# A change to a kernel

A Trainium2 kernel in raw Bass for eight cores. Each change is traced through the code before it is run; then its result is given, and at the end why.

## The inputs

From the reference program:

~~~python
kernel_name = 'mk_prb_d1_jaxref_1024_896dfb'
def setup_inputs(seed: int = 0):
    np.random.seed(seed)
    _w = jnp.asarray
    def _L0_attn_setup():
        import jax, jax.numpy as jnp
        import numpy as np
        D_MODEL = 1024
        B, S = (4, 4096)
        def _linear_scan(x_scan, a):
            def combine(l, r):
                al, xl = l
                ar, xr = r
                return (al * ar, ar * xl + xr)
            _, h = jax.lax.associative_scan(combine, (a, x_scan), axis=1)
            return h
        key = jax.random.key(seed)
        ks = jax.random.split(key, 4)
        scale = 1.0 / np.sqrt(D_MODEL)
        return {'x': jax.random.normal(ks[0], (B, S, D_MODEL), dtype=jnp.float32), 'Wg': jax.random.normal(ks[1], (D_MODEL, D_MODEL), dtype=jnp.float32) * scale, 'bg': jnp.zeros((D_MODEL,), dtype=jnp.float32), 'Wv': jax.random.normal(ks[2], (D_MODEL, D_MODEL), dtype=jnp.float32) * scale, 'bv': jnp.zeros((D_MODEL,), dtype=jnp.float32), 'Wd': jax.random.normal(ks[3], (D_MODEL, D_MODEL), dtype=jnp.float32) * scale, 'bd': jnp.ones((D_MODEL,), dtype=jnp.float32)}
    _L0_attn_in = _L0_attn_setup()
    def _L0_ffn_setup():
        import jax, jax.numpy as jnp
        import numpy as np
        HIDDEN = 1024
        INNER = 4096
        def _weight_quant(w):
            scale = 1.0 / jnp.clip(jnp.mean(jnp.abs(w)), 1e-05)
            wq = jnp.clip(jnp.round(w * scale), -1.0, 1.0) / scale
            return w + jax.lax.stop_gradient(wq - w)
        def _act_quant(x):
            scale = 127.0 / jnp.clip(jnp.max(jnp.abs(x), axis=-1, keepdims=True), 1e-05)
            xq = jnp.clip(jnp.round(x * scale), -128.0, 127.0) / scale
            return x + jax.lax.stop_gradient(xq - x)
        def _bitlinear(x, w):
            return jnp.einsum('bsi,oi->bso', _act_quant(x), _weight_quant(w))
        key = jax.random.key(seed)
        k0, k1, k2, k3 = jax.random.split(key, 4)
        x = jax.random.normal(k0, (4, 2048, HIDDEN), dtype=jnp.float32)
        w_gate = jax.random.normal(k1, (INNER, HIDDEN), dtype=jnp.float32) / np.sqrt(HIDDEN)
        w_up = jax.random.normal(k2, (INNER, HIDDEN), dtype=jnp.float32) / np.sqrt(HIDDEN)
        w_down = jax.random.normal(k3, (HIDDEN, INNER), dtype=jnp.float32) / np.sqrt(INNER)
        return {'x': x, 'w_gate': w_gate, 'w_up': w_up, 'w_down': w_down}
    _L0_ffn_in = _L0_ffn_setup()
    _d = {
        "L0_attn_x": _L0_attn_in["x"],
        "L0_attn_Wg": _L0_attn_in["Wg"],
        "L0_attn_bg": _L0_attn_in["bg"],
        "L0_attn_Wv": _L0_attn_in["Wv"],
        "L0_attn_bv": _L0_attn_in["bv"],
        "L0_attn_Wd": _L0_attn_in["Wd"],
        "L0_attn_bd": _L0_attn_in["bd"],
        "L0_ffn_w_gate": _L0_ffn_in["w_gate"],
        "L0_ffn_w_up": _L0_ffn_in["w_up"],
        "L0_ffn_w_down": _L0_ffn_in["w_down"],
    }
    _x0 = _d["L0_attn_x"]
    _d["L0_attn_x"] = jax.random.normal(jax.random.fold_in(jax.random.key(seed), 1), (8, 4096, 1024), dtype=_x0.dtype)
    del _x0
    return _d
~~~

## The kernel

This version passes the check below. Parts that the changes do not touch are left out, as marked.

~~~python
import numpy as np
import concourse.bass as bass
import concourse.mybir as mybir
from concourse.bass_utils import run_bass_kernel_spmd
from contextlib import ExitStack
F32 = mybir.dt.float32
BF16 = mybir.dt.bfloat16
FP8 = mybir.dt.float8e4
I32 = mybir.dt.int32
AF = mybir.ActivationFunctionType
OP = mybir.AluOpType
AX = mybir.AxisListType
MAGIC = 12582912.0
RSQRT_SEED = 1597463007.0
T_TOK = 4096
D = 1024
INNER = 4096
TB = 512
NB = T_TOK // TB
NT = T_TOK // 128
EPS = 1e-5
SB0 = 16512
A0 = SB0
B0 = A0 + 32768
C0 = B0 + 32768
D0 = C0 + 32768
E0 = D0 + 65536
# ... lines 28 to 32 left out
class Line:
    def __init__(self, sem):
        self.sem = sem
        self.code = []
        self.passed = {}
    def need(self, toks):
        for tok in toks:
            if tok is None:
                continue
            sem, val = tok
            if self.passed.get(sem.name, 0) < val:
                self.passed[sem.name] = val
                self.code.append(lambda e, _s=sem, _v=val: e.wait_ge(_s.h, _v))
    def do(self, build, *toks):
        self.need(toks)
        sem = self.sem
        sem.n += 1
        self.code.append(lambda e, _b=build, _s=sem: _b(e).then_inc(_s.h, 1))
        return (sem, sem.n)
    def plain(self, build, *toks):
        self.need(toks)
        self.code.append(lambda e, _b=build: _b(e))
    def dma(self, sem, build, *toks):
        self.need(toks)
        sem.n += 16
        self.code.append(lambda e, _b=build, _s=sem: _b(e).then_inc(_s.h, 16))
        return (sem, sem.n)
# ... lines 60 to 62 left out
def build_program():
    nc = bass.Bass("TRN2", target_bir_lowering=False)
    d_x = nc.dram_tensor("x", [T_TOK, D], F32, kind="ExternalInput").ap()
    d_xT = nc.dram_tensor("xT", [NB, 8, 128, TB], F32, kind="ExternalInput").ap()
    d_wa = nc.dram_tensor("wattn", [24, 128, 1024], F32, kind="ExternalInput").ap()
    d_w = [nc.dram_tensor(n, [16, 128, 2048], F32, kind="ExternalInput").ap()
           for n in ("wgate", "wup", "wdown")]
    d_bias = nc.dram_tensor("biasT", [128, 24], F32, kind="ExternalInput").ap()
    d_cst = nc.dram_tensor("consts", [128, 4], F32, kind="ExternalInput").ap()
    d_ones = nc.dram_tensor("ones", [128, 128], F32, kind="ExternalInput").ap()
    d_out = nc.dram_tensor("out", [NB, 8, 128, TB], F32, kind="ExternalOutput").ap()
    d_dp = nc.dram_tensor("scr_dp", [NB, 4, 128], F32, kind="Internal").ap()
    d_hT = nc.dram_tensor("scr_hT", [NB, 8, 128, TB], F32, kind="Internal").ap()
    es = ExitStack()
    def at(name, shape, dt, off):
        return nc.alloc_sbuf_tensor_at(name, shape, dt, offset=off)
    with es:
# ... lines 80 to 89 stand in the diff
        o = E0
        xs_off = [o, o + 4096]
        o += 8192
        tr = [at(f"tr{j}", [128, 1024], BF16, o + j * 2048) for j in range(3)]
        o += 6144
        xqT_off = o
        xqT = [at(f"xqT{j}", [128, 8, 128], BF16, o + j * 2048) for j in range(2)]
# ... lines 97 to 102 stand in the diff
        o += 2048
        H_off = o
        H = at("H", [128, INNER], F32, o)
        o += 16384
        xin = [at("xin0", [128, D], F32, xs_off[0]), at("xin1", [128, D], F32, xs_off[1]),
               at("xin2", [128, D], F32, H_off + 8192), at("xin3", [128, D], F32, H_off + 12288)]
# ... lines 109 to 114 stand in the diff
            sm["o"] += -(-cols * 4 // 32) * 32
            return t
        ones = small("ones_sb", 128)
        dps = small("dps", NT)
        bias = small("bias", 24)
        cst = small("cst", 4)
        carry = small("carry", 8)
        mv = at("mv", [128, NT, 2], F32, sm["o"])
        sm["o"] += NT * 8
        rstd = small("rstd", NT)
        bn = at("bn", [128, 4, 12], F32, sm["o"])
        sm["o"] += 192
        ve = small("ve", 4)
        n1 = small("n1", 4)
# ... lines 129 to 135 stand in the diff
        pb = [nc.alloc_psum_tensor(f"pb{j}", [128, 512], F32) for j in range(8)]
        sems = {}
        def sem(name):
            s = Sem(name)
            s.h = es.enter_context(nc.semaphore(name))
            sems[name] = s
            return s
        G = sem("G")
        pe, dve, act = Line(sem("PE_s")), Line(sem("DVE_s")), Line(sem("ACT_s"))
# ... lines 145 to 152 stand in the diff
        XT = [sem(f"XT{j}") for j in range(2)]
        OS = [sem(f"OS{j}") for j in range(2)]
        DP, BC = sem("DP"), sem("BC")
        C_MAGIC = cst[:, 0:1]
        C_NMAGIC1 = cst[:, 1:2]
        for dst, src in ((cst, d_cst), (bias, d_bias), (ones, d_ones)):
            act.dma(G, lambda e, o=dst, i=src: e.dma_start(out=o[:], in_=i))
        consts_in = (G, G.n)
        ring = {"n": 0, "free": [None, None, None]}
        def turn(fill, out_ap, *out_free):
            j = ring["n"] % 3
            ring["n"] += 1
            full = fill(tr[j], ring["free"][j])
            tok = sp.dma(TR[j], lambda e, o=out_ap, i=tr[j]: e.dma_start_transpose(o, i[:]),
                         full, *out_free)
            ring["free"][j] = tok
            return tok
# ... lines 170 to 173 left out
        def load_x(i, j):
            x_full[i] = sp.dma(XL[j], lambda e, o=xin[j], i_=d_x[i * 128:(i + 1) * 128, :]:
                               e.dma_start(out=o[:], in_=i_), x_free[j])
        bn_done = {}
        def stats(i, j):
            t = i % 4
            a = dve.do(lambda e, o=bn[:, t, 0:6], i_=xin[j][:, 0:512]: e.bn_stats(o, i_), x_full[i])
            b = dve.do(lambda e, o=bn[:, t, 6:12], i_=xin[j][:, 512:1024]: e.bn_stats(o, i_))
            bn_done[i] = dve.do(lambda e, o=mv[:, i, :], i_=bn[:, t, :]: e.bn_aggr(o, i_), a, b)
        rstd_done = {}
        def newton(b):
# ... lines 185 to 187 left out
            t = dve.do(lambda e: e.tensor_scalar(ve[:], var4, EPS, None, OP.add), bn_done[4 * b + 3])
            t = dve.do(lambda e: e.tensor_scalar(n1[:].bitcast(I32), ve[:].bitcast(I32), 1, None, OP.logical_shift_right), t)
            t = dve.do(lambda e: e.tensor_scalar(yi, n1[:].bitcast(I32), -1.0, RSQRT_SEED, OP.mult, OP.add), t)
            for _ in range(3):
                t = dve.do(lambda e: e.tensor_tensor(n1[:], y, y, OP.mult), t)
                t = dve.do(lambda e: e.scalar_tensor_tensor(n2[:], n1[:], -0.5, ve[:], OP.mult, OP.mult), t)
                t = dve.do(lambda e: e.scalar_tensor_tensor(y, n2[:], 1.5, y, OP.add, OP.mult), t)
            rstd_done[b] = t
        def norm(i, j):
            b, t = divmod(i, 4)
            def fill(tile, free):
                tok = dve.do(lambda e, o=tile, i_=xin[j], m=mv[:, i, 0:1], r=rstd[:, i:i + 1]:
                             e.tensor_scalar(o[:], i_[:], m, r, OP.subtract, OP.mult),
                             rstd_done[b], free)
                x_free[j] = tok
                return tok
            tok = turn(fill, xnT[b % 2][:, :, t * 128:(t + 1) * 128], xnT_free.get(b - 2))
            xnT_full.setdefault(b, []).append(tok)
        wa_full = {}
        wa_free = {}
        wa_cast = {}
        def load_wa(t):
            wa_full[t] = sp.dma(WL[t % 8], lambda e, o=wa_stage[t % 8], i_=d_wa[t]:
                                e.dma_start(out=o[:], in_=i_), wa_free.get(t - 8))
        def cast_wa(t):
            m, mat = divmod(t, 3)
            dst, src = Wa[:, t * 1024:(t + 1) * 1024], wa_stage[t % 8]
            if mat == 0 or (mat == 2 and m % 2):
                tok = act.do(lambda e: e.activation(dst, src[:], AF.Copy, bias=0.0, scale=1.0), wa_full[t])
            else:
# ... lines 218 to 267 stand in the diff
        def mean_bcast(mat, tok):
            return pe.do(lambda e, r=wsc[:, 8 * mat + 5:8 * mat + 6]:
                         e.matmul(pb[7][:, 0:1], ones[:], r, start=True, stop=True), tok, misc_free["t"])
        def mean_scales(mat, tok):
            c = 8 * mat
            col = [wsc[:, c + k:c + k + 1] for k in range(6)]
            t = dve.do(lambda e: e.tensor_scalar(col[4], pb[7][:, 0:1], 1.0 / (D * INNER), EPS, OP.mult, OP.max), tok)
            misc_free["t"] = t
            t = dve.do(lambda e: e.reciprocal(col[0], col[4]), t)
            t = dve.do(lambda e: e.reciprocal(col[1], col[0]), t)
            t = dve.do(lambda e: e.tensor_scalar(col[2], col[1], 0.5, None, OP.mult), t)
            sc_done[mat] = dve.do(lambda e: e.tensor_scalar(col[3], col[1], -0.5, None, OP.mult), t)
# ... lines 280 to 301 stand in the diff
            j = i % 2
            def fill(tile, free):
                tok = dve.do(lambda e, o=tile: e.tensor_scalar(o[:], xin[j][:], -MAGIC, None, OP.add),
# ... lines 305 to 311 stand in the diff
        n_wa = {"n": 0}
        def load_wa_to(n):
            while n_wa["n"] < min(n, 24):
                load_wa(n_wa["n"])
                n_wa["n"] += 1
        load_wa_to(8)
        act.need([consts_in])
        pe.need([consts_in])
        t0 = dve.do(lambda e: e.memset(carry[:], 0.0))
        carry_tok = [t0] * 8
        for j in range(4):
            stats(j, j)
        newton(0)
        for j in range(4):
            norm(j, j)
        for t in range(6):
            cast_wa(t)
        bank_free = [None] * 8
        h_free = [None] * 4
# ... lines 331 to 353 stand in the diff
                    for j in range(4):
                        load_x(4 + j, j)
# ... lines 356 to 363 stand in the diff
                        pe.need([wa_cast[t]])
                    for k in range(8):
                        def mm(e, l=Wa[:, t * 1024 + k * 128:t * 1024 + (k + 1) * 128],
                               r=xnT[b % 2][:, k, :], o=bank[:], k=k):
                            return e.matmul(o, l, r, start=(k == 0), stop=(k == 7))
                        if k < 7:
                            pe.plain(mm)
                        else:
                            toks.append(pe.do(mm))
                if m == 7:
# ... lines 374 to 386 stand in the diff
                d2 = dve.do(lambda e, o=hx[hj], a=sd[p], i=sg[p], c=carry[:, m:m + 1]:
                            e.tensor_tensor_scan(o[:], a[:], i[:], c, OP.mult, OP.add),
                            a4, d1, h_free[hj], carry_tok[m])
                scan_done[s] = d2
                carry_tok[m] = dve.do(lambda e, o=carry[:, m:m + 1], i=hx[hj][:, TB - 1:TB]:
                                      e.tensor_copy(o, i), d2)
                h_free[hj] = h_stored[(b, m)] = sp.dma(
                    HS[hj], lambda e, o=d_hT[b, m], i=hx[hj]: e.dma_start(out=o, in_=i[:]), carry_tok[m])
# ... lines 395 to 402 left out
                    if m - late == 2:
                        newton(n)
                    if m - late in (2, 3):
                        for j in (2 * (m - late) - 4, 2 * (m - late) - 3):
                            norm(4 * n + j, j)
                if m - late == 4 and b + 2 < NB:
                    for j in range(4):
                        load_x(4 * (b + 2) + j, j)
# ... lines 411 to 467 stand in the diff
                       dp_done[4 * b + 3], sc_done[2])
            dp_stored[b] = pool.dma(DP, lambda e: e.dma_start(out=d_dp[b].rearrange("t p -> p t"), in_=dps[:, cols],
                                                              allow_slow_non_contiguous=True), t)
# ... lines 471 to 482 stand in the diff
            t1 = sp.dma(HL[j], lambda e: e.dma_start(out=hx[j][:], in_=d_hT[b, m]), hx_free[j], h_stored[(b, m)])
            t2 = sp.dma(XT[j], lambda e: e.dma_start(out=xt[j][:], in_=d_xT[b, m]), xt_free[j])
            hx_full[g] = (t1, t2)
        def down(g, bank):
            b, m = divmod(g, 8)
            j = g % 2
            pe.need([bank_free[bank]])
            if m == 0:
                pe.need(qT_full[b])
            if g < 8:
                pe.need([wq_done[2][2 * m], wq_done[2][2 * m + 1]])
            for c in range(32):
                def mm(e, l=Wq[2][:, (m * 32 + c) * 128:(m * 32 + c + 1) * 128], r=qT[b % 2][:, c, :],
                       o=pb[bank][:], c=c):
                    return e.matmul(o, l, r, start=(c == 0), stop=(c == 31))
                if c < 31:
                    pe.plain(mm)
                else:
                    down_done[(b, m)] = pe.do(mm)
            a = dve.do(lambda e: e.tensor_tensor(hx[j][:], hx[j][:], xt[j][:], OP.add), *hx_full[g])
            t = dve.do(lambda e: e.tensor_tensor(xt[j][:], pb[bank][:], bc[:], OP.mult),
                       down_done[(b, m)], bc_tok["full"], a)
            bank_free[bank] = t
            bc_tok["free"] = t
            t = dve.do(lambda e: e.tensor_tensor(hx[j][:], hx[j][:], xt[j][:], OP.add), t)
            xt_free[j] = t
# ... lines 509 to 613 stand in the diff
            quant_turn(i, pc)
        down(54, 6)
        down(55, 0)
        down_scale_in(NB - 1)
        for m in range(8):
            down(56 + m, (1, 2, 3, 4, 5, 6, 0, 1)[m])
        for j in range(2):
            sp.need([(OS[j], OS[j].n)])
        block = es.enter_context(nc.Block())
        @block.sync
        def _(e):
            sp.run(e)
        @block.gpsimd
        def _(e):
            pool.run(e)
        @block.vector
        def _(e):
            dve.run(e)
        @block.scalar
        def _(e):
            act.run(e)
        @block.tensor
        def _(e):
# ... lines 637 to 639 left out
def kernel(L0_attn_x, L0_attn_Wg, L0_attn_bg, L0_attn_Wv, L0_attn_bv,
# ... lines 641 to 646 left out
    bias = np.concatenate([np.asarray(v, f).reshape(8, 128).T for v in (L0_attn_bg, L0_attn_bv, L0_attn_bd)], axis=1)
# ... lines 648 to 653 left out
    cst[:, 0] = MAGIC
    cst[:, 1] = -(MAGIC - 1.0)
    common = dict(wattn=wa, wgate=gate_up(L0_ffn_w_gate), wup=gate_up(L0_ffn_w_up), wdown=wd,
                  biasT=np.ascontiguousarray(bias), consts=cst, ones=np.ones((128, 128), f))
# ... lines 658 to 661 left out
    for b in range(B):
        xT = np.ascontiguousarray(x[b].reshape(NB, TB, 8, 128).transpose(0, 2, 3, 1))
        in_maps.append(dict(x=np.ascontiguousarray(x[b]), xT=xT, **common))
# ... lines 665 to 667 left out
~~~

## The check

Each version is built for the chip and then run in the instruction-level simulator with its race detector on. The run must end, and the outputs must be finite and agree with the reference within bounds. A version can fail by a data race, a semaphore race, a deadlock, NaN or inf, wrong values, a read of memory that it has not written, or a refusal by the build. The simulator fills memory that was never written with NaN and refuses most reads of bytes that still belong to an earlier tile.

## Change 1, to the kernel above

~~~diff
--- before.py
+++ after.py
@@ -80,10 +80,6 @@
         Wq = [at("Wgq", [128, 16384 * 2], FP8, A0), at("Wuq", [128, 16384 * 2], FP8, B0),
               at("Wdq", [128, 16384 * 2], FP8, C0)]
         wa_stage = [at(f"wast{j}", [128, 1024], F32, C0 + j * 4096) for j in range(8)]
-        wq_stage = [at(f"wqst{j}", [128, 2048], F32, C0 + j * 8192) for j in range(4)]
-        wq_stage16 = [at(f"wqsh{j}", [128, 2048], BF16, C0 + j * 8192) for j in range(4)]
-        wd_stage = [at(f"wdst{j}", [128, 2048], F32, D0 + 32768 + j * 8192) for j in range(4)]
-        wd_stage16 = [at(f"wdsh{j}", [128, 2048], BF16, D0 + 32768 + j * 8192) for j in range(4)]
         Wa = at("Wa", [128, 24 * 1024], BF16, D0)
         xnT = [at(f"xnT{j}", [128, 8, TB], BF16, D0 + 49152 + j * 8192) for j in range(2)]
         qT = [at(f"qT{j}", [128, 32, TB], BF16, D0 + j * 32768) for j in range(2)]
@@ -97,6 +93,7 @@
         o += 4096
         hx = [at(f"hx{j}", [128, TB], F32, o + j * 2048) for j in range(4)]
         xt = hx[2:4]
+        hx_off = o
         o += 8192
         bc_off = o
         bc = at("bc", [128, TB], F32, o)
@@ -109,6 +106,14 @@
         sg = [at("sg0", [128, TB], F32, H_off), at("sg1", [128, TB], F32, H_off + 2048)]
         th = [at("th0", [128, TB], F32, H_off + 4096), at("th1", [128, TB], F32, xqT_off + 2048)]
         sd = [at("sd0", [128, TB], F32, H_off + 6144), at("sd1", [128, TB], F32, bc_off)]
+        slot_at = [C0 + j * 8192 for j in range(4)] + [B0 + j * 8192 for j in range(4)]
+        slot_at += [hx_off, hx_off, hx_off + 4096]
+        slot_cols = [2048] * 9 + [1024] * 2
+        slot32 = [at(f"slot{j}", [128, n], F32, a) for j, (a, n) in enumerate(zip(slot_at, slot_cols))]
+        slot16 = [at(f"sloth{j}", [128, n], BF16, a) for j, (a, n) in enumerate(zip(slot_at, slot_cols))]
+        junk = [at("junk0", [128, 2048], FP8, xqT_off), at("junk1", [128, 2048], FP8, bc_off)]
+        Hb = [H, at("H1", [128, INNER], F32, D0 + 32768), at("H2", [128, INNER], F32, D0 + 49152)]
+        xqT.append(at("xqT2", [128, 8, 128], BF16, hx_off + 4096))
         sm = {"o": o}
         def small(name, cols, dt=F32):
             t = at(name, [128, cols], dt, sm["o"])
@@ -129,7 +134,7 @@
         n2 = small("n2", 4)
         acc = small("acc", 48)
         wsc = small("wsc", 24)
-        dx = small("dx", 4)
+        dx = small("dx", 8)
         q_s = small("q_s", 16)
         dpall = small("dpall", NT)
         assert sm["o"] <= 229344, sm["o"]
@@ -145,8 +150,7 @@
         sp, pool = Line(None), Line(None)
         XL = [sem(f"XL{j}") for j in range(4)]
         WL = [sem(f"WL{j}") for j in range(8)]
-        UL = [sem(f"UL{j}") for j in range(4)]
-        DL = [sem(f"DL{j}") for j in range(4)]
+        UL = [sem(f"UL{j}") for j in range(11)]
         TR = [sem(f"TR{j}") for j in range(3)]
         HS = [sem(f"HS{j}") for j in range(4)]
         HL = [sem(f"HL{j}") for j in range(2)]
@@ -218,50 +222,105 @@
                 tok = dve.do(lambda e: e.tensor_copy(dst, src[:]), wa_full[t])
             wa_free[t] = tok
             wa_cast[t] = tok
-        visits = [(0, 0, u) for u in range(16)] + [(1, 0, u) for u in range(16)]
-        visits += [(0, 1, u) for u in range(16)] + [(1, 1, u) for u in range(16)]
-        visits += [(2, 0, u) for u in range(16)]
-        n_c = len(visits)
-        visits += [(2, 1, u) for u in range(16)]
+        plan = []
+        def put(mat, second, u, slot, load=True, keep=False, half=None):
+            c0, n = (u * 2048, 2048) if half is None else (u * 2048 + half * 1024, 1024)
+            plan.append((mat, second, c0, n, slot, load, keep))
+        for u in range(16):
+            put(0, 0, u, u % 8, keep=u >= 10)
+        put(1, 0, 4, 0)
+        put(1, 0, 5, 1)
+        for u in range(10, 16):
+            put(0, 1, u, u - 8, load=False)
+        for u in range(10):
+            put(0, 1, u, u % 8)
+        for u in range(6, 16):
+            put(1, 0, u, (2, 3, 4, 5, 6, 7, 4, 5, 6, 7)[u - 6])
+        for u in range(4):
+            put(1, 0, u, u, keep=True)
+        for u in range(16):
+            put(1, 1, u, u % 4, load=u >= 4)
+        for u in range(2, 16):
+            put(2, 0, u, (u - 2) % 4)
+        put(2, 0, 0, 2, keep=True)
+        put(2, 0, 1, 3, keep=True)
+        for u in range(8):
+            put(2, 1, u, 2 + u % 2, load=u >= 2)
+        for u in range(8, 12):
+            put(2, 1, u, 8 if u % 2 == 0 else 3)
+        for u in range(12, 16):
+            put(2, 1, u, 9, half=0)
+            put(2, 1, u, 10, half=1)
+        n_p1 = [max(v for v, p in enumerate(plan) if p[0] == mat and not p[1]) + 1 for mat in range(3)]
         v_full = {}
         v_done = {}
+        slot_free = {}
         sc_done = {}
         wq_done = {0: {}, 1: {}, 2: {}}
         abs_done = {}
-        def stage_of(v):
-            return (wq_stage[v % 4], wq_stage16[v % 4], UL[v % 4]) if v < n_c else \
-                (wd_stage[v % 4], wd_stage16[v % 4], DL[v % 4])
-        def load_visit(v, *toks):
-            mat, _, u = visits[v]
-            buf, _, s = stage_of(v)
-            free = v_done.get(v - 4) if v != n_c and (v < n_c or v >= n_c + 4) else None
-            v_full[v] = sp.dma(s, lambda e: e.dma_start(out=buf[:], in_=d_w[mat][u]), free, *toks)
+        junk_done = [None, None]
+        nv = {"load": 0, "done": 0}
+        def load_visit(v):
+            mat, second, c0, n, slot, _, _ = plan[v]
+            u, off = divmod(c0, 2048)
+            v_full[v] = sp.dma(UL[slot], lambda e, o=slot32[slot], i=d_w[mat][u][:, off:off + n]:
+                               e.dma_start(out=o[:], in_=i), *slot_free.get(slot, ()))
+        def loads(last):
+            while nv["load"] < min(last, len(plan)):
+                v = nv["load"]
+                slot = plan[v][4]
+                busy = [w for w in range(nv["done"], v) if plan[w][4] == slot or (slot > 8 and plan[w][4] == 8)]
+                if plan[v][5]:
+                    if busy:
+                        return
+                    load_visit(v)
+                nv["load"] += 1
         def visit(v):
-            mat, second, u = visits[v]
-            buf, half, _ = stage_of(v)
+            mat, second, c0, n, slot, _, keep = plan[v]
+            buf, half = slot32[slot], slot16[slot]
+            full = v_full[max(w for w in v_full if plan[w][4] == slot and w <= v)]
             c = 8 * mat
+            u = c0 // 2048
             if not second:
-                tok = act.do(lambda e, a=acc[:, mat * 16 + u:mat * 16 + u + 1]:
-                             e.activation(buf[:], buf[:], AF.Abs, bias=0.0, scale=1.0, accum_out=a), v_full[v])
-                v_done[v] = tok
+                col = acc[:, mat * 16 + u:mat * 16 + u + 1]
+                out = junk[mat // 2][:] if keep else buf[:]
+                if keep:
+                    tok = act.do(lambda e: e.activation(out, buf[:], AF.Abs, bias=0.0, scale=1.0, accum_out=col,
+                                                        saturate=False), full, last_scan["t"] if mat == 2 else None)
+                    junk_done[mat // 2] = tok
+                else:
+                    tok = act.do(lambda e: e.activation(out, buf[:], AF.Abs, bias=0.0, scale=1.0, accum_out=col), full)
+                slot_free[slot] = [tok]
                 abs_done[mat] = tok
                 return
-            dst = Wq[mat][:, u * 2048:(u + 1) * 2048]
-            if u % 2 == 0:
+            dst = Wq[mat][:, c0:c0 + n]
+            over = slot_free.get(u // 4, ()) if mat == 2 and u // 4 != slot else ()
+            if v % 2 == 0:
                 tok = dve.do(lambda e, s=wsc[:, c + 3:c + 4]:
                              e.tensor_scalar(dst, buf[:], s, None, OP.is_lt, saturate=False),
-                             v_full[v], sc_done[mat])
+                             full, sc_done[mat], *over)
                 tok = dve.do(lambda e, s=wsc[:, c + 2:c + 3]:
                              e.scalar_tensor_tensor(dst, buf[:], s, dst, OP.is_gt, OP.subtract, saturate=False), tok)
             else:
                 tok = act.do(lambda e, s=wsc[:, c:c + 1]:
                              e.activation(buf[:], buf[:], AF.Identity, bias=C_MAGIC, scale=s),
-                             v_full[v], sc_done[mat])
+                             full, sc_done[mat])
                 tok = act.do(lambda e: e.activation(half[:], buf[:], AF.Relu, bias=C_NMAGIC1, scale=1.0), tok)
-                tok = dve.do(lambda e: e.tensor_scalar(dst, half[:], 2.0, -1.0, OP.min, OP.add, saturate=False), tok)
-            v_done[v] = tok
+                tok = dve.do(lambda e: e.tensor_scalar(dst, half[:], 2.0, -1.0, OP.min, OP.add, saturate=False),
+                             tok, *over)
+            slot_free[slot] = [tok]
+            if slot > 8:
+                slot_free[8] = [tok]
+            if slot == 8:
+                slot_free[9] = slot_free[10] = [tok]
             wq_done[mat][u] = tok
+        def visits_to(n):
+            while nv["done"] < n:
+                loads(nv["done"] + 1)
+                visit(nv["done"])
+                nv["done"] += 1
         misc_free = {"t": None}
+        last_scan = {"t": None}
         def mean_sum(mat):
             return dve.do(lambda e, o=wsc[:, 8 * mat + 5:8 * mat + 6], i=acc[:, mat * 16:mat * 16 + 16]:
                           e.tensor_reduce(o, i, AX.X, OP.add), abs_done[mat])
@@ -280,22 +339,23 @@
         xq_full = {}
         xq_scale = {}
         xqT_free = {}
+        def xq_slot(i):
+            return i if i < 3 else (i - 3) % 2
         def ffn_x1(i):
-            j = i % 2
-            x = xin[j]
-            s = [q_s[:, k:k + 1] for k in range(4)]
+            x = xin[i % 2]
             t = dve.do(lambda e, m=mv[:, i, 0:1], r=rstd[:, i:i + 1]:
                        e.tensor_scalar(x[:], x[:], m, r, OP.subtract, OP.mult), x_full[i])
-            t = dve.do(lambda e: e.tensor_reduce(s[0], x[:], AX.X, OP.max, apply_absolute_value=True), t)
-            t = dve.do(lambda e: e.tensor_scalar(s[1], s[0], EPS, None, OP.max), t)
-            t2 = dve.do(lambda e: e.reciprocal(s[2], s[1]), t)
-            ts = dve.do(lambda e: e.tensor_scalar(s[3], s[2], 127.0, None, OP.mult), t2)
-            xq_scale[i] = dve.do(lambda e, o=dx[:, 2 * j:2 * j + 1], w=wsc[:, 1:2]:
-                                 e.tensor_scalar(o, s[1], 1.0 / 127.0, w, OP.mult, OP.mult),
-                                 sc_done[0], silu_done.get(i - 2))
-            xq_scale[i] = dve.do(lambda e, o=dx[:, 2 * j + 1:2 * j + 2], w=wsc[:, 9:10]:
-                                 e.tensor_scalar(o, s[1], 1.0 / 127.0, w, OP.mult, OP.mult), sc_done[1])
-            xq_round[i] = act.do(lambda e: e.activation(x[:], x[:], AF.Identity, bias=C_MAGIC, scale=s[3]), ts)
+            t = dve.do(lambda e: e.tensor_reduce(q_s[:, 0:1], x[:], AX.X, OP.max, apply_absolute_value=True), t)
+            xq_max[i] = dve.do(lambda e: e.tensor_scalar(q_s[:, 1:2], q_s[:, 0:1], EPS, 1.0 / 127.0, OP.max, OP.mult), t)
+            ts = dve.do(lambda e: e.reciprocal(q_s[:, 2:3], q_s[:, 1:2]), xq_max[i])
+            xq_round[i] = act.do(lambda e: e.activation(x[:], x[:], AF.Identity, bias=C_MAGIC, scale=q_s[:, 2:3]), ts)
+        def ffn_dx(i):
+            j = 2 * (i % 4)
+            dve.do(lambda e, o=dx[:, j:j + 1], w=wsc[:, 1:2]: e.tensor_scalar(o, q_s[:, 1:2], w, None, OP.mult),
+                   xq_max[i], sc_done[0], silu_done.get(i - 4))
+            xq_scale[i] = dve.do(lambda e, o=dx[:, j + 1:j + 2], w=wsc[:, 9:10]:
+                                 e.tensor_scalar(o, q_s[:, 1:2], w, None, OP.mult), sc_done[1])
+        xq_max = {}
         xq_round = {}
         silu_done = {}
         def ffn_x2(i):
@@ -305,7 +365,14 @@
                              xq_round[i], free)
                 x_free[j] = tok
                 return tok
-            xq_full[i] = turn(fill, xqT[j][:], xqT_free.get(i - 2) if i > 1 else scan_done.get(63))
+            free = {0: junk_done[0], 1: last_scan["t"], 2: last_scan["t"]}.get(i)
+            if i == 2:
+                free2 = h_stored[(7, 6)]
+            else:
+                free2 = xqT_free.get(i - 3 if i < 5 else i - 2)
+            xq_full[i] = turn(fill, xqT[xq_slot(i)][:], free, free2)
+            if i + 2 < NT:
+                load_x(i + 2, j)
         load_x_order = [(0, j) for j in range(4)]
         for i, j in load_x_order:
             load_x(j, j)
@@ -331,23 +398,11 @@
         h_stored = {}
         scan_done = {}
         step_rel = {}
-        nv = {"load": 0, "done": 0}
-        def loads_to(n):
-            while nv["load"] < min(n, n_c):
-                v = nv["load"]
-                load_visit(v, *([wa_free[16 + 2 * v], wa_free[17 + 2 * v]] if v < 4 else []))
-                nv["load"] += 1
-        def visits_to(n):
-            while nv["done"] < min(n, n_c):
-                loads_to(nv["done"] + 1)
-                visit(nv["done"])
-                nv["done"] += 1
-                loads_to(nv["done"] + 4)
         mean_tok = {}
         for b in range(NB):
             for m in range(8):
                 s = 8 * b + m
-                base = 3 * (s % 2)
+                bk = [(3 * s + mat) % 7 for mat in range(3)]
                 if b == 0:
                     load_wa_to(8 + 3 * (m + 1))
                 if b == 0 and m == 1:
@@ -356,8 +411,8 @@
                 toks = []
                 for mat in range(3):
                     t = 3 * m + mat
-                    bank = pb[base + mat]
-                    pe.need([bank_free[base + mat]])
+                    bank = pb[bk[mat]]
+                    pe.need([bank_free[bk[mat]]])
                     if m == 0 and mat == 0:
                         pe.need(xnT_full[b])
                     if b == 0:
@@ -374,13 +429,13 @@
                     xnT_free[b] = toks[2]
                 p = s % 2
                 fr = scan_done.get(s - 2)
-                a1 = act.do(lambda e, o=sg[p], i=pb[base], c=bias[:, m:m + 1]:
+                a1 = act.do(lambda e, o=sg[p], i=pb[bk[0]], c=bias[:, m:m + 1]:
                             e.activation(o[:], i[:], AF.Sigmoid, bias=c, scale=1.0), toks[0], fr)
-                a2 = act.do(lambda e, o=th[p], i=pb[base + 1], c=bias[:, 8 + m:9 + m]:
+                a2 = act.do(lambda e, o=th[p], i=pb[bk[1]], c=bias[:, 8 + m:9 + m]:
                             e.activation(o[:], i[:], AF.Tanh, bias=c, scale=1.0), toks[1])
-                a3 = act.do(lambda e, o=sd[p], i=pb[base + 2], c=bias[:, 16 + m:17 + m]:
+                a3 = act.do(lambda e, o=sd[p], i=pb[bk[2]], c=bias[:, 16 + m:17 + m]:
                             e.activation(o[:], i[:], AF.Sigmoid, bias=c, scale=1.0), toks[2])
-                bank_free[base], bank_free[base + 1], bank_free[base + 2] = a1, a2, a3
+                bank_free[bk[0]], bank_free[bk[1]], bank_free[bk[2]] = a1, a2, a3
                 a4 = act.do(lambda e, o=sd[p]: e.activation(o[:], o[:], AF.Copy, bias=0.001, scale=0.998), a3)
                 hj = s % 4
                 d1 = dve.do(lambda e, o=sg[p], i=th[p]: e.tensor_tensor(o[:], o[:], i[:], OP.mult), a2)
@@ -411,57 +466,95 @@
                 if m == 4 and b + 2 == NB:
                     load_x(0, 0)
                     load_x(1, 1)
-                if s == 7:
-                    loads_to(4)
-                if s >= 8:
-                    visits_to((s - 7) * 64 // 54)
+                if s >= 3:
+                    if s == 6:
+                        for j in range(4):
+                            slot_free[j] = [wa_free[16 + 2 * j], wa_free[17 + 2 * j]]
+                    if s >= 6 or nv["done"] == 0:
+                        loads(nv["done"] + 9 if s >= 6 else 4)
+                if s >= 5:
+                    visits_to(min((s - 4) * 48 // 53, 48) if s < 60 else 48 + s - 59 if s > 60 else 48)
                 for mat in (0, 1):
-                    if mat in abs_done and mat not in mean_tok and nv["done"] >= 16 * (mat + 1):
-                        mean_tok[mat] = [s, mean_sum(mat), None]
-                    if mat in mean_tok and mat not in sc_done and s == mean_tok[mat][0] + 1:
+                    if mat not in mean_tok and nv["done"] >= n_p1[mat]:
+                        mean_tok[mat] = [s, mean_sum(mat)]
+                    if mat in mean_tok and mat not in sc_done and s == mean_tok[mat][0] + 2:
                         mean_scales(mat, mean_bcast(mat, mean_tok[mat][1]))
+                if s == 57:
+                    ffn_x1(0)
                 if s == 58:
-                    ffn_x1(0)
-                if s == 59:
                     ffn_x2(0)
-        visits_to(64)
+                if s == 61:
+                    ffn_dx(0)
+        last_scan["t"] = carry_tok[7]
         attn_done = (pe.sem, pe.sem.n)
-        h_w = {}
         q_done = {}
         stt_done = {}
         qT_full = {}
         down_done = {}
-        ev_done = {}
         bc_tok = {"full": None, "free": None}
         dp_done = {}
-        last_scan = scan_done[63]
+        def Hof(i):
+            return Hb[i] if i < 3 else H
+        def group(i, s, mat, bank):
+            pe.need([bank_free[bank]])
+            if s == 0:
+                pe.need([xq_full[i]])
+            if i == 0:
+                pe.need([wq_done[mat][2 * s], wq_done[mat][2 * s + 1]])
+            for k in range(8):
+                def mm(e, l=xqT[xq_slot(i)][:, k, :], r=Wq[mat][:, (s * 8 + k) * 512:(s * 8 + k + 1) * 512],
+                       o=pb[bank][:], k=k):
+                    return e.matmul(o, l, r, start=(k == 0), stop=(k == 7))
+                if k < 7:
+                    pe.plain(mm)
+            return pe.do(mm)
+        def silu(i, s, bank, tok):
+            before = 0 if i == 3 else i - 1
+            free = q_done[(before, s // 2, 1)] if i >= 3 else (last_scan["t"] if i == 0 else attn_done)
+            c = dx[:, 2 * (i % 4):2 * (i % 4) + 1]
+            bank_free[bank] = silu_done[(i, s)] = act.do(
+                lambda e, o=Hof(i)[:, s * 512:(s + 1) * 512], p=pb[bank]:
+                e.activation(o, p[:], AF.Silu, bias=0.0, scale=c), tok, free, xq_scale[i])
+            silu_done[i] = silu_done[(i, s)]
+        def hidden(i, s, bank, tok):
+            h = Hof(i)
+            c = dx[:, 2 * (i % 4) + 1:2 * (i % 4) + 2]
+            bank_free[bank] = stt_done[(i, s)] = dve.do(
+                lambda e, o=h[:, s * 512:(s + 1) * 512], p=pb[bank]:
+                e.scalar_tensor_tensor(o, p[:], c, o, OP.mult, OP.mult), silu_done[(i, s)], tok, xq_scale[i])
+            if s == 4:
+                dve.do(lambda e: e.tensor_reduce(q_s[:, 4:5], h[:, 0:2048], AX.X, OP.max,
+                                                 apply_absolute_value=True), stt_done[(i, 3)])
+            if s == 6:
+                dve.do(lambda e: e.tensor_reduce(q_s[:, 5:6], h[:, 2048:3072], AX.X, OP.max,
+                                                 apply_absolute_value=True), stt_done[(i, 5)])
         def quant_scales(i):
-            s = [q_s[:, 4 + k:5 + k] for k in range(8)]
-            t = dve.do(lambda e: e.tensor_reduce(s[2], H[:, 3072:4096], AX.X, OP.max, apply_absolute_value=True),
-                       stt_done[(i, 7)])
-            t = dve.do(lambda e: e.tensor_reduce(s[3], q_s[:, 4:7], AX.X, OP.max), t)
-            t = dve.do(lambda e: e.tensor_scalar(s[4], s[3], EPS, None, OP.max), t)
-            t2 = dve.do(lambda e: e.reciprocal(s[5], s[4]), t)
-            t2 = dve.do(lambda e: e.tensor_scalar(s[6], s[5], 127.0, None, OP.mult), t2)
-            dp_done[i] = dve.do(lambda e, o=dpall[:, i:i + 1], w=wsc[:, 17:18]:
-                                e.tensor_scalar(o, s[4], 1.0 / 127.0, None, OP.mult), t)
-            return t2
+            h, dp = Hof(i), dpall[:, i:i + 1]
+            t = dve.do(lambda e: e.tensor_reduce(q_s[:, 6:7], h[:, 3072:4096], AX.X, OP.max,
+                                                 apply_absolute_value=True), stt_done[(i, 7)])
+            t = dve.do(lambda e: e.tensor_reduce(q_s[:, 7:8], q_s[:, 4:7], AX.X, OP.max), t)
+            dp_done[i] = dve.do(lambda e: e.tensor_scalar(dp, q_s[:, 7:8], EPS, 1.0 / 127.0, OP.max, OP.mult), t)
+            return dve.do(lambda e: e.reciprocal(q_s[:, 8:9], dp), dp_done[i])
         def quant_round(i, pc, tok):
-            hp = H[:, pc * 1024:(pc + 1) * 1024]
-            q_done[(i, pc, 0)] = act.do(lambda e: e.activation(hp, hp, AF.Identity, bias=C_MAGIC, scale=q_s[:, 10:11]),
+            hp = Hof(i)[:, pc * 1024:(pc + 1) * 1024]
+            q_done[(i, pc, 0)] = act.do(lambda e: e.activation(hp, hp, AF.Identity, bias=C_MAGIC, scale=q_s[:, 8:9]),
                                         tok)
         def quant_turn(i, pc):
             b, t = divmod(i, 4)
-            hp = H[:, pc * 1024:(pc + 1) * 1024]
+            hp = Hof(i)[:, pc * 1024:(pc + 1) * 1024]
             def fill(tile, free):
-                tok = dve.do(lambda e, o=tile: e.tensor_scalar(o[:], hp, -MAGIC, None, OP.add),
-                             q_done[(i, pc, 0)], free)
-                q_done[(i, pc, 1)] = tok
-                return tok
-            free = down_done.get((b - 2, 7)) if b >= 2 else (attn_done if b == 0 else v_done[n_c + 15])
-            more = [v_done[n_c + k] for k in range(12, 16)] if b == 1 else []
-            tok = turn(fill, qT[b % 2][:, pc * 8:(pc + 1) * 8, t * 128:(t + 1) * 128], free, *more)
+                q_done[(i, pc, 1)] = dve.do(lambda e, o=tile: e.tensor_scalar(o[:], hp, -MAGIC, None, OP.add),
+                                            q_done[(i, pc, 0)], free)
+                return q_done[(i, pc, 1)]
+            free = down_done[(b - 2, 7)] if b >= 2 else (attn_done if b == 0 else q_done[(2, 3, 1)])
+            tok = turn(fill, qT[b % 2][:, pc * 8:(pc + 1) * 8, t * 128:(t + 1) * 128], free)
             qT_full.setdefault(b, []).append(tok)
+        def quant(i, s):
+            for pc in ((0, 1), (2,), (3,))[s]:
+                quant_round(i, pc, qtok["t"] if pc == 0 else None)
+            for pc in ((0, 1), (2,), (3,))[s]:
+                quant_turn(i, pc)
+        qtok = {"t": None}
         def down_scale(b):
             cols = slice(4 * b, 4 * b + 4)
             t = dve.do(lambda e, w=wsc[:, 17:18]: e.tensor_scalar(dps[:, cols], dpall[:, cols], w, None, OP.mult),
@@ -471,12 +564,11 @@
         def down_scale_in(b):
             row = d_dp[b].rearrange("(o t) p -> o (t p)", o=1).to_broadcast([128, TB])
             bc_tok["full"] = pool.dma(BC, lambda e: e.dma_start(out=bc[:], in_=row),
-                                      dp_stored[b], bc_tok["free"], last_scan)
+                                      dp_stored[b], bc_tok["free"], last_scan["t"], junk_done[1])
         dp_stored = {}
-        gcount = {"load": 0, "done": 0}
         hx_full = {}
-        hx_free = [h_stored[(7, 4)], h_stored[(7, 5)]]
-        xt_free = [h_stored[(7, 6)], h_stored[(7, 7)]]
+        hx_free = [None, None]
+        xt_free = [None, None]
         def load_hx(g):
             b, m = divmod(g, 8)
             j = g % 2
@@ -509,105 +601,87 @@
             hx_free[j] = sp.dma(OS[j], lambda e: e.dma_start(out=d_out[b, m], in_=hx[j][:]), t)
             if g + 2 < 64:
                 load_hx(g + 2)
-        load_hx(0)
-        load_hx(1)
         place = {}
         for g in range(64):
             b, m = divmod(g, 8)
             if b == 0:
-                place[5 * 8 + 5 + 3 * m] = g
+                place[50 + (5 * m) // 2] = g
             elif b < 6:
                 place[4 * (b + 1) * 8 + 7 + 4 * m] = g
             elif b == 6 and m < 6:
                 place[28 * 8 + 7 + 4 * m] = g
-        wv = {"load": n_c, "done": n_c}
-        pair = 0
-        qtok = None
-        for i in range(NT):
-            if i + 2 < NT:
-                load_x(i + 2, i % 2)
+        bkn = {"n": 0}
+        def next_bank():
+            bkn["n"] += 1
+            return bkn["n"] % 6
+        for n in range(48):
+            half, r = divmod(n, 24)
+            i, s = divmod(r, 8)
+            bank = next_bank()
+            tok = group(i, s, half, bank)
+            if half == 0:
+                silu(i, s, bank, tok)
+            else:
+                if i > 0 and s < 3:
+                    quant(i - 1, s)
+                hidden(i, s, bank, tok)
+                if s == 7:
+                    xqT_free[i] = tok
+                    qtok["t"] = quant_scales(i)
+            if (half, i, s) in ((0, 0, 0), (0, 1, 0), (1, 0, 4), (1, 1, 4)):
+                j = 1 + i + 2 * half
+                ffn_x1(j)
+                ffn_dx(j)
+            if (half, i, s) in ((0, 0, 2), (0, 1, 2), (1, 1, 0), (1, 2, 0)):
+                ffn_x2(1 + i + half)
+            loads(len(plan) if nv["done"] >= 64 else 68)
+            visits_to(52 + -(-12 * (n + 1) // 20) if n < 20 else 64 + (16 * (n - 19)) // 28)
+        for j in range(4):
+            assert nv["load"] <= 80 + 8
+        slot_free[8] = [h_stored[(7, m)] for m in range(4, 8)] + [xqT_free[2]]
+        for i in range(3, NT):
             for s in range(8):
                 sl = 8 * i + s
-                pg, pu = 2 * (sl % 3), 2 * (sl % 3) + 1
-                for mat, bank in ((0, pg), (1, pu)):
-                    pe.need([bank_free[bank]])
-                    if s == 0 and mat == 0:
-                        pe.need([xq_full[i]])
-                    if i == 0:
-                        pe.need([wq_done[mat][2 * s], wq_done[mat][2 * s + 1]])
-                    for k in range(8):
-                        def mm(e, l=xqT[i % 2][:, k, :], r=Wq[mat][:, (s * 8 + k) * 512:(s * 8 + k + 1) * 512],
-                               o=pb[bank][:], k=k):
-                            return e.matmul(o, l, r, start=(k == 0), stop=(k == 7))
-                        if k < 7:
-                            pe.plain(mm)
-                        else:
-                            tok = pe.do(mm)
-                    if mat == 0:
-                        g_tok = tok
-                    else:
-                        u_tok = tok
+                pg, pu = next_bank(), next_bank()
+                g_tok = group(i, s, 0, pg)
+                u_tok = group(i, s, 1, pu)
+                if s < 3:
+                    quant(i - 1, s)
+                silu(i, s, pg, g_tok)
+                hidden(i, s, pu, u_tok)
                 if s == 7:
                     xqT_free[i] = u_tok
-                if i > 0 and s == 0:
-                    quant_round(i - 1, 0, qtok)
-                    quant_round(i - 1, 1, None)
-                    quant_turn(i - 1, 0)
-                    quant_turn(i - 1, 1)
-                if i > 0 and s == 1:
-                    quant_round(i - 1, 2, None)
-                    quant_turn(i - 1, 2)
-                if i > 0 and s == 2:
-                    quant_round(i - 1, 3, None)
-                    quant_turn(i - 1, 3)
-                hs = H[:, s * 512:(s + 1) * 512]
-                free = q_done[(i - 1, s // 2, 1)] if i > 0 else last_scan
-                a = act.do(lambda e, o=hs, p=pb[pg], c=dx[:, 2 * (i % 2):2 * (i % 2) + 1]:
-                           e.activation(o, p[:], AF.Silu, bias=0.0, scale=c), g_tok, free, xq_scale[i])
-                bank_free[pg] = a
-                if s == 7:
-                    silu_done[i] = a
-                t = dve.do(lambda e, o=hs, p=pb[pu], c=dx[:, 2 * (i % 2) + 1:2 * (i % 2) + 2]:
-                           e.scalar_tensor_tensor(o, p[:], c, o, OP.mult, OP.mult), a, u_tok)
-                bank_free[pu] = t
-                stt_done[(i, s)] = t
-                if s == 4:
-                    dve.do(lambda e: e.tensor_reduce(q_s[:, 4:5], H[:, 0:2048], AX.X, OP.max,
-                                                     apply_absolute_value=True), stt_done[(i, 3)])
-                if s == 6:
-                    dve.do(lambda e: e.tensor_reduce(q_s[:, 5:6], H[:, 2048:3072], AX.X, OP.max,
-                                                     apply_absolute_value=True), stt_done[(i, 5)])
-                if s == 7:
-                    qtok = quant_scales(i)
-                if i + 1 < NT and s == 2:
+                    qtok["t"] = quant_scales(i)
+                if 4 <= i < NT - 1 and s == 2:
                     ffn_x1(i + 1)
-                if i + 1 < NT and s == 3:
+                    ffn_dx(i + 1)
+                if 4 <= i < NT - 1 and s == 3:
                     ffn_x2(i + 1)
-                if i < 2:
-                    visits_to(64 + sl + 1)
-                if sl == 17:
+                if sl == 25:
                     mw = mean_sum(2)
-                if sl == 18:
+                if sl == 27:
                     mean_scales(2, mean_bcast(2, mw))
-                    for v in range(n_c, n_c + 4):
-                        load_visit(v, attn_done)
-                if 20 <= sl < 36:
-                    v = n_c + sl - 20
-                    visit(v)
-                    if v + 4 < n_c + 16:
-                        load_visit(v + 4)
-                if i == 4 and s == 7:
+                if 25 <= sl < 48:
+                    loads(len(plan))
+                    visits_to(min(80 + max(sl - 27, 0), len(plan)))
+                if sl == 47:
+                    hx_free[0] = hx_free[1] = slot_free[9][0]
+                    xt_free[0] = xt_free[1] = slot_free[10][0]
+                    load_hx(0)
+                    load_hx(1)
+                if i == 5 and s == 0:
                     down_scale(0)
+                if i == 5 and s == 4:
                     down_scale_in(0)
                 if i >= 8 and i % 4 == 0 and s == 0:
                     down_scale(i // 4 - 1)
+                if sl in place:
+                    down(place[sl], 6)
                 if i >= 8 and i % 4 == 0 and s == 4:
                     down_scale_in(i // 4 - 1)
-                if sl in place:
-                    down(place[sl], 6)
         i = NT - 1
         down_scale(NB - 1)
-        quant_round(i, 0, qtok)
+        quant_round(i, 0, qtok["t"])
         for pc in range(1, 4):
             quant_round(i, pc, None)
         for pc in range(4):
~~~

### Trace

1. Hunks in order.
 - The wq/wd staging tensors go.
 - `hx_off` is recorded.
 - New `slot32`/`slot16` (11 slots at C0, B0 and hx), `junk`, `Hb`, and `xqT[2]` at `hx_off + 4096`.
 - `dx` grows to 8 columns.
 - `UL` becomes 11 semaphores and `DL` goes.
 - `visits` becomes `plan`, with `slot_free`, `loads` and a new `visit`.
 - `ffn_x1` is split and gains `ffn_dx`; `ffn_x2` now also loads x.
 - The attention loop rotates 7 banks, starts weight loads at s=3 and visits at s=5.
 - The FFN becomes 48 groups for tiles 0..2, then a loop from tile 3.
 - The place table and the `hx`/`xt` frees are reworked.

2. Addresses. A0=16512, B0=49280, C0=82048, D0=114816, E0=180352. From the printed increments, xqT is at 194688, hx at 198784, bc at 206976, H at 209024, and the small area at 225408. `dx` goes from 16 to 32 bytes, and both round to 32, so the small area does not grow. Slots 0..3 cover C0..C0+32768, slots 4..7 cover B0..B0+32768, slot 8 covers hx0..3, slot 9 hx0..1 and slot 10 hx2..3. `junk0` is 2048 bytes on xqT0, `junk1` 2048 bytes on bc. H1 is at D0+32768 and H2 at D0+49152, ending at D0+65536. Every tensor fits.

3. Plan counts. Sizes are 16, +2=18, +6=24, +10=34, +10=44, +4=48, +16=64, +14+2=80, +8=88, +4=92, +8=100. Mat 0's first pass is v 0..15, and mat 1's ends at v=47. Entries with `load=False` find an earlier load in the same slot: (0,1,10) uses slot 2, where (0,0,10) was loaded, and (1,1,0) uses slot 0, loaded by (1,0,0). The kept visits write `junk` instead of `buf`, so the data survives. This closes.

4. Do writes of Wq[1] at B0 hit live slots 4..7? Their last readers are the Abs visits of mat 1. The first Wq[1] write needs `sc_done[1]`, which follows `abs_done[1]` at v=47 through the mean chain. Earlier DVE and ACT reads for mat 0 were waited for by the reloads of those slots. Closed by `sc_done[mat]` in `visit`.

5. Who else uses slots 0..3? `wa_stage[j]` is at `C0 + j * 4096` for 8 stages, so slot 0 covers stages 0,1, slot 1 stages 2,3, slot 2 stages 4,5, and slot 3 stages 6,7. The old code guarded the first four loads with `[wa_free[16 + 2 * v], wa_free[17 + 2 * v]]` and began at `if s == 7: loads_to(4)`. The new guard is `slot_free[j] = [wa_free[16 + 2 * j], wa_free[17 + 2 * j]]`, set only at `s == 6`.

6. Can a load precede that guard? Trip s=3 (b=0, m=3): `if s >= 3:` holds, `s == 6` does not, and `if s >= 6 or nv["done"] == 0` holds because no visit has been made. So `loads(nv["done"] + 9 if s >= 6 else 4)` becomes `loads(4)`. v=0: `put(0, 0, 0, 0)` has slot 0, load True and `busy` empty, so `load_visit(0)` runs. Its waits are `*slot_free.get(0, ())`, which is empty. The same holds for v=1,2,3 into slots 1,2,3. After that nv["load"]=4. s=4 and s=5 add nothing, and at s=5 `visits_to((1*48)//53)` is 0. At s=6 the guard is set, but v 0..3 have already been issued without it. Only v=8 and later would use it.

7. What are the stages doing then? `load_wa_to(8 + 3 * (m + 1))` has issued t up to 19 at m=3, and issues 20,21,22 at m=4 and 23 at m=5. Tile 20 goes to stage 4 = C0+16384, inside slot 2; tiles 22 and 23 go to stages 6 and 7, inside slot 3. `load_wa(20)` waits only for `wa_free.get(12)`. Slot 2's load (v=2) was issued at m=3 on UL2, and nothing on SP waits for UL2 before `load_wa(20)`. So two DMAs write the same 4096 bytes per partition with no wait between them.

8. Does the shared SP queue order them? The Trainium skill says in its DMA page that DMAs through the same engine or queue are not ordered, and that only the full completion semaphore orders them. Its scheme of descriptors sharing an SDMA engine does not make the second write follow the first. The suspicion therefore stands.

9. Could hidden lines rescue it? The cast placement is in left-out lines, so it is not certain exactly when tile 16 or 17 is cast. Tile 20 does not depend on it: its load is issued after v=2's in SP order, with the printed waits only. No UL2 wait can arise before it through ACT: the first reader of UL2 is `visit(2)`, and `visits_to` reaches 1 only at s=6. The h stores on SP wait for `carry_tok[m]`, which is DVE scan progress, not UL2. The pair is unordered on every schedule.

10. Consequence beyond the overlap: tile 20 landing last puts attention weights under visit 2, so the Abs sum would be wrong; v=2 landing last corrupts the cast of tile 20. The race detector has the earlier claim, since the DMAs conflict before any output exists. At s=3 itself, tiles 18 and 19 (stages 2,3, in slot 1) were also just issued, and v=1's load waits for neither WL nor their casts by any printed wait.

11. Banks in the attention loop: `(3*s+mat)%7` gives s=0: 0,1,2; s=1: 3,4,5; s=2: 6,0,1. Each is gated by `bank_free`, and pb[7] is left to the mean. The FFN uses banks 0..5 with `next_bank`, and `down` uses 6. Closed by `pe.need([bank_free[bank]])`.

12. H reuse: tile 3 writes H after `q_done[(0, s // 2, 1)]`, and tile 4 after `q_done[(3, ...)]`; `quant(i - 1, s)` is traced before `silu`, so the keys exist. H1 and H2 lie over Wa and xnT and wait for `attn_done`. qT[1] waits for `q_done[(2, 3, 1)]`, which DVE counts after tile 1's reads. `dx` columns rotate by 4 with `silu_done.get(i - 4)`, and the `hidden` readers sit earlier on DVE than `xq_max[i]`, which DVE has waited for before `ffn_dx` writes. No fault found.

13. Slot 8: could it load before its h_stored guard? In the 48-group loop `loads(len(plan))` stops at v=82 (slot 2 busy with v=80), since at most 80 visits are done. v=88 is reached only after `slot_free[8]` is set. That closes. The left-aside risk is the `saturate=False` keyword on `activation` with an FP8 output, on which the Trainium skill says nothing; it would be a build refusal.

14. Weighing. No wait cycle appears in what was traced. Certain on every schedule is the unordered overlap at C0: loads v 0..3 issued at s=3 with an empty `slot_free`, against `load_wa(20..23)` and the tiles still staged. The forecast is a data race between DMA writes in SBUF, met in the first attention block.

Verdict before the run: it fails with a data race (chance of passing: 3 in 100).

### Result

The version failed with a data race.

~~~text
RaceCondition: Single-core race (core 0)
WRITE(slot0_80) without proper synchronization with prior op READ(wast0_46) which is DVE instruction #50, but this WRITE is only synchronized with DVE instructions through #49. The current op is SDMA packets on HWDGE queue of SP (qSPDynamicHW) engines 0,1,2,3,4,5,6,7,8,9,10,11,12,13,14,15 (#36 on engine 0).
Prior Instruction I-1388 : DVE TensorCopy out=[dt.bfloat16@Wa_54_set+16384:[[24576, 128], [1, 1024]]] in=[dt.float32@wast0_46_set:[[1024, 128], [1, 1024]]]  update:S[DVE_s]++1
Current Instruction I-178 :  SP DMACopy out=[dt.float32@slot0_80_set:[[2048, 128], [1, 2048]]] in=[dt.float32@wgate_set:[[2048, 128], [1, 2048]]] queue=qSPDynamicHW mode=Copy oob_is_err=True cce_op=AluOpType.bypass single_packet=False ant_dge_precooked=True  update:S[UL0]+=16
~~~

## Trying a fix

Step 6 found it: `slot0` is v=0's unguarded load at s=3. `Wa` offset 16384 is tile 16, whose DVE cast reads `wast0`. Since `wa_free[16..23]` arrive only at s=6, the first four loads belong in slots 4..7, which keeps the early start.

~~~diff
--- before.py
+++ after.py
@@ -228,5 +228,5 @@
             plan.append((mat, second, c0, n, slot, load, keep))
         for u in range(16):
-            put(0, 0, u, u % 8, keep=u >= 10)
+            put(0, 0, u, (u + 4) % 8 if u < 8 else u % 8, keep=u >= 10)
         put(1, 0, 4, 0)
         put(1, 0, 5, 1)
~~~

Loads v=0..3 now fill B0, which holds nothing until `Wq[1]` is written after `sc_done[1]`. Loads v=4..7 reach slots 0..3 at s=6, behind the eight cast tokens. Entries from u=8 keep their slots, so kept data is still found; v=8 waits for visit 4 instead of visit 0, and no wait cycle follows. The main risk is a second fault in the large FFN rewrite, hidden so far. Chance of passing: 83 in 100.

The patched version failed with a data race.

~~~text
RaceCondition: Single-core race (core 0)
WRITE(junk1_103) without proper synchronization with prior op WRITE(junk1_103) which is Activation instruction #387, but this WRITE is only synchronized with Activation instructions through #383.
Prior Instruction I-5685 : ACT Activation out=[dt.float8e4@junk1_103_set:[[2048, 128], [1, 2048]], dt.float32@acc_118_set+32:[[48, 128], [1, 1]]] in=[dt.float32@slot2_82_set:[[2048, 128], [1, 2048]], 0, 1, 0] func=ActivationFunctionType.Abs  update:S[ACT_s]++1
Current Instruction I-5687 : ACT Activation out=[dt.float8e4@junk1_103_set:[[2048, 128], [1, 2048]], dt.float32@acc_118_set+33:[[48, 128], [1, 1]]] in=[dt.float32@slot3_83_set:[[2048, 128], [1, 2048]], 0, 1, 0] func=ActivationFunctionType.Abs  update:S[ACT_s]++1
~~~

### A second try, on top of the first

The first fault is gone, and one that it hid now shows. Columns 32 and 33 of `acc` are mat 2, u=0 and u=1: visits 78 and 79, both `keep`, and both write `junk1`. By `64 + (16 * (n - 19)) // 28` they fall at n=46 and n=47. Between them only `hidden` and the loads are traced, so no ACT instruction stands between, and the second waits only for `full` and `last_scan["t"]`. The detector finds it synchronized through #383, short of #387. The `junk0` writes come at most one a step, and the wait of `a4` for `a3` covers the earlier one. The change's single `junk1` with no wait set this off. A repair can make a kept visit wait for the previous writer, which `junk_done` already records.

~~~diff
--- before.py
+++ after.py
@@ -287,5 +287,6 @@
                 if keep:
                     tok = act.do(lambda e: e.activation(out, buf[:], AF.Abs, bias=0.0, scale=1.0, accum_out=col,
-                                                        saturate=False), full, last_scan["t"] if mat == 2 else None)
+                                                        saturate=False), full, last_scan["t"] if mat == 2 else None,
+                                 junk_done[mat // 2])
                     junk_done[mat // 2] = tok
                 else:
~~~

`junk_done[mat // 2]` is None for the first kept visit and afterwards the token of an earlier ACT instruction, so the wait covers the overlapping write and cannot close a cycle. No buffer or count moves. The remaining risk lies after n=47: the slots over `hx`, `Wq[2]` over its own staging, and the reworked `down` places. Their printed waits and orders of tokens agree when counted through. Chance of passing: 82 in 100.

The patched version passed the check.

The run confirms both patches together; the patched version was not run on a chip. The first cures the staging race, but v=8..11 now wait for visits 4..7 instead of 0..3. Nothing reads `junk`, so the second changes no value and only gives the detector the wait that it asks for. Shifting the entries from u=8 too would keep that distance, but only if `u - 8` and the slots of `put(1, 0, 4, 0)` and `put(1, 0, 5, 1)` were shifted alike; otherwise the kept data would be overwritten or misread. "`wa_free[16..23]` arrive only at s=6" is false: `pe.need([wa_cast[t]])` at m=5 needs tiles 16 and 17. "only `hidden` and the loads" omits `group` and `quant_scales`.

## Why change 1 failed

A load that SP issues into staging bytes must wait for the last compute instruction that reads the tile staged there. The Trainium skill calls unsynchronized access to the same memory a real hazard. The old kernel put `wa_free[16 + 2 * v]` and `wa_free[17 + 2 * v]` on its first four loads, which began at s=7. Change 1 issued them at s=3 with `slot_free` still empty. A chip could therefore cast gate weights as attention weights (not run).

The second fault has its own rule: the detector orders two writes of one engine to the same SBUF bytes by the waits or explicit drains that cover them, not by their place in the program. The old kernel had no `junk`; each of its Abs visits wrote its own staging buffer, whose reload waited for that visit.

The trace in hindsight. The forecast was right. Steps 5 and 6 decided it: aliased stages and four loads with empty waits. Step 14 includes "the tiles still staged", which covers the reported pair. Steps 7 to 9 worked out another pair, slot 2 against `load_wa(20)`, that the message does not name.

Step 6 is false in "Only v=8 and later would use it". At s=6 of the failing version `loads(9)` stops at v=8, since slot 0 is busy, and then `visit(0)` overwrites `slot_free[0]`. v=9 to 11 likewise wait for visits 1 to 3, so no load uses the guard. In the patched version v=4 to 7 do use it.

Step 11 is false in "`down` uses 6" for the tail: the printed calls `down(55, 0)` and `down(56 + m, (1, 2, 3, 4, 5, 6, 0, 1)[m])` use banks 0 to 6, each gated by `bank_free`.

Step 3 closed the kept visits on the survival of their data and did not ask what orders successive writes to `junk`; the first try's run showed that gap as a second race.

Step 13's doubt over `saturate=False` is settled for the build: the program ran in the simulator, and the patched version keeps the keyword. Step 9 used the left-out cast placement only as an open point.

To carry over. When a change moves prefetch loads earlier over aliased staging buffers, check at the trip that issues each load that its release tokens are already recorded, and that any token which replaces them before a load uses them is itself ordered after them. Check a shared scratch output in SBUF the same way: for this detector each write needs a wait, at it or earlier on its engine, or an explicit drain, that covers the write before it.
